# A change to a kernel

A Trainium2 kernel in raw Bass. Each change is traced through the code before it is run; then its result is given, and at the end why.

## The inputs

From the reference program:

~~~python
kernel_name = 'mk_macaron_d1_jaxref_r8_5de910'
_drawn_inputs = setup_inputs
def setup_inputs(seed: int=0):
    np.random.seed(seed)
    _w = jnp.asarray
    def _L0_attn_setup():
        import jax, jax.numpy as jnp
        import numpy as np
        BATCH, SEQ, D_MODEL, STATE_DIM = (8, 256, 128, 128)
        def _cayley_circulant_eigenvalues(a_params, n):
            half_n = n // 2
            a_full = jnp.zeros((n,), dtype=a_params.dtype)
            a_full = a_full.at[1:half_n].set(a_params[:half_n - 1])
            a_full = a_full.at[half_n + 1:].set(-a_params[:half_n - 1][::-1])
            omega = jnp.fft.fft(a_full).imag
            w2 = omega * omega
            denom = 1.0 + w2
            return ((1.0 - w2) / denom + 1j * (-2.0 * omega / denom)).astype(jnp.complex64)
        key = jax.random.key(seed)
        k1, k2, k3, k4 = jax.random.split(key, 4)
        u = jax.random.normal(k1, (BATCH, SEQ, D_MODEL), dtype=jnp.float32)
        a_params = jax.random.normal(k2, (STATE_DIM // 2,), dtype=jnp.float32) * 0.1
        B_w = jax.random.normal(k3, (STATE_DIM, D_MODEL), dtype=jnp.float32) / np.sqrt(D_MODEL).astype(np.float32)
        C_w = jax.random.normal(k4, (D_MODEL, STATE_DIM), dtype=jnp.float32) / np.sqrt(STATE_DIM).astype(np.float32)
        D = jnp.zeros((D_MODEL,), dtype=jnp.float32)
        return {'u': u, 'a_params': a_params, 'B_w': B_w, 'C_w': C_w, 'D': D}
    _L0_attn_in = _L0_attn_setup()
    def _L0_ffn_setup():
        import jax, jax.numpy as jnp
        import numpy as np
        B, S, D = (4, 256, 128)
        E = 8
        F = 512
        T = B * S
        CAP = 160
        key = jax.random.key(seed)
        k1, k2, k3, k4 = jax.random.split(key, 4)
        inputs = jax.random.normal(k1, (B, S, D), dtype=jnp.float32)
        gate_w = jax.random.normal(k2, (D, E), dtype=jnp.float32) / np.sqrt(D)
        w1 = jax.random.normal(k3, (E, D, F), dtype=jnp.float32) / np.sqrt(D)
        w2 = jax.random.normal(k4, (E, F, D), dtype=jnp.float32) / np.sqrt(F)
        return {'inputs': inputs, 'gate_w': gate_w, 'w1': w1, 'w2': w2}
    _L0_ffn_in = _L0_ffn_setup()
    _d = {'L0_attn_u': _L0_attn_in['u'], 'L0_attn_a_params': _L0_attn_in['a_params'], 'L0_attn_B_w': _L0_attn_in['B_w'], 'L0_attn_C_w': _L0_attn_in['C_w'], 'L0_attn_D': _L0_attn_in['D'], 'L0_ffn_gate_w': _L0_ffn_in['gate_w'], 'L0_ffn_w1': _L0_ffn_in['w1'], 'L0_ffn_w2': _L0_ffn_in['w2']}
    _x0 = _d['L0_attn_u']
    _d['L0_attn_u'] = jax.random.normal(jax.random.fold_in(jax.random.key(seed), 1), (8, 512, 128), dtype=_x0.dtype)
    del _x0
    return _d
def setup_inputs(seed=0):
    import zlib
    import numpy as np
    out = dict(_drawn_inputs(seed))
    spreads = {'L0_attn_D': (0.0, 0.8)}
    factors = {}
    for name, (base, spread) in spreads.items():
        noise = np.random.default_rng([zlib.crc32(name.encode()), seed]).standard_normal(out[name].shape)
        drawn = base * np.exp(spread * noise) if base else spread * noise
        out[name] = jnp.asarray(drawn.astype(out[name].dtype))
    for name, factor in factors.items():
        out[name] = (out[name] * factor).astype(out[name].dtype)
    return out
~~~

## The kernel

This version passes the check below. Parts that the changes do not touch are left out, as marked.

~~~python
import concourse.bass as bass
from concourse import mybir
from contextlib import ExitStack
def macaron_moe_ssm_kernel(nc, x_in, x_turned, a_params, b_w, c_w, c_w_turned, d_skip, gate_w, w1, w2,
                           const_center, const_early, const_late, out):
    F32, F16, BF16, I16, I32, U32 = (mybir.dt.float32, mybir.dt.float16, mybir.dt.bfloat16, mybir.dt.int16,
                                     mybir.dt.int32, mybir.dt.uint32)
    ALU, ACT, AX = mybir.AluOpType, mybir.ActivationFunctionType, mybir.AxisListType.X
    NB, SEQ, D = x_in.shape
    E, _, F = w1.shape
    P = 128
    T = NB * SEQ
    TB = SEQ // P
    NG = SEQ // TB
    PITCH = D + E
    NT = T // P
    CAP = 160
    SLOTS = E * CAP
    NS = SLOTS // P
    FC = F // P
    HC = FC // 2
    Q = 32
    SW = 64
    NSTRIP = SLOTS // SW
    PIECES = [[(0, NB)], [(0, NB // 2), (NB // 2, NB)]]
    LAST = NB - 1
    YW = 2 * E + 2 * PITCH
    TURNED = [(0, 4), (4, NB - 1)]
    HALF = NT // 2
    RANKS = [2, 6]
    SKIP = 2.0 * T
    EPS = 1e-5
    ctx = ExitStack()
    with ctx:
        def sb(name, shape, dt=F32):
            return ctx.enter_context(nc.sbuf_tensor(name, shape, dt))
        def sem(name):
            return ctx.enter_context(nc.semaphore(name))
        pair = [ctx.enter_context(nc.psum_tensor(f"pair{i}", [P, 1024], F32)) for i in range(4)]
        bank = [pair[i // 2][:, (i % 2) * 512:(i % 2 + 1) * 512] for i in range(8)]
# ... lines 41 to 44 left out
        def part(n):
            at[0] += n
            return ce[:, at[0] - n:at[0]]
        ident, sines = part(P), part(P)
        before_p, after_p = part(P), part(P)
# ... lines 50 to 57 left out
        place_no = sb("place_no", [P, SW, NT], I16)
        warm_in = sb("warm_in", [P, SEQ], BF16)
        ones_bf = sb("ones_bf", [P, P], BF16)
        restart = [[sb(f"restart{n}_{k}", [P, E, (b1 - b0) * TB], BF16) for k, (b0, b1) in enumerate(PIECES[n])]
# ... lines 62 to 69 left out
        gate_c = sb("gate_c", [P, Q])
        w1s = sb("w1s", [P, E, F])
        w2s = sb("w2s", [P, E, FC, D])
        xt = sb("xt", [P, T])
# ... lines 74 to 123 left out
        vt = sb("vt", [P, TB, P])
# ... lines 125 to 128 left out
        tab = sb("tab", [P, E + TB * PITCH])
# ... lines 130 to 147 left out
        x1_dram = nc.dram_tensor("x1_scratch", [T, D], F32, kind="Internal").ap()
        x_rows = x_in.rearrange("b s d -> (b s) d")
        out_rows = out.rearrange("b s d -> (b s) d")
        def tiles(rows, b):
            return rows[b * SEQ:(b + 1) * SEQ, :].rearrange("(p c) d -> p c d", c=TB)
# ... lines 153 to 157 left out
        d_xt = [sem(f"d_xt{b}") for b in range(NB)]
        d_x1 = [sem(f"d_x1_{b}") for b in range(NB)]
        d_fill = sem("d_fill")
        d_gather = [sem(f"d_gather{j}") for j in range(NS)]
# ... lines 162 to 167 left out
        xj_r, vt_ps, vt_sb, k_ps, k_sb, k0_sb, gate_parts, out_table, turns = (
            sem(n) for n in ("xj_r", "vt_ps", "vt_sb", "k_ps", "k_sb", "k0_sb", "gate_parts", "out_table", "turns"))
        logits = sem("logits")
        lgT_ps, lgT_sb = sem("lgT_ps"), sem("lgT_sb")
        def piece(n, k):
            return n * len(PIECES[0]) + k
        def hot_parts(n, k):
            t0, t1 = (b * TB for b in PIECES[n][k])
            return [(t0, (t0 + t1) // 2), ((t0 + t1) // 2, t1)]
        def parts_before(n, k):
            return sum(len(hot_parts(m, j)) for m in range(2) for j in range(len(PIECES[m])) if (m, j) < (n, k))
# ... lines 179 to 183 left out
        h_ps, h_sb, eo_ps, eo_sb, row_ps, row_sb = (sem(n) for n in ("h_ps", "h_sb", "eo_ps", "eo_sb", "row_ps",
                                                                     "row_sb"))
        svar, ssd_r, snb_r, u_r = (sem(n) for n in ("svar", "ssd_r", "snb_r", "u_r"))
        uT_ps, uT_sb, v_ps, va_r, z_r = (sem(n) for n in ("uT_ps", "uT_sb", "v_ps", "va_r", "z_r"))
# ... lines 188 to 190 left out
        def y_pair(b):
            return pair[b % 2][:, :].rearrange("p (h c) -> p h c", h=2)
        def y_copy(b):
            return yb[:, b % 2, :, E:E + 2 * PITCH].rearrange("p h (r c) -> p h r c", c=PITCH)
        first = bank[5][:, 256:256 + 2 * TB * E].rearrange("p (k r e) -> p k r e", k=2, e=E)
        def experts_before(j):
            return -(-(j + 1) * P // CAP)
        def tiles_before(e):
            return -(-(e + 1) * CAP // P)
        def steps(text):
            return [(word[0], int(word[1])) for word in text.split()]
        pe_steps = steps("i0 x1 i1 x2 u0 i2 d0 i3 u1 i4 l0 l1 u2 i5 d1 i6 i7 l2 l3 l4 l5 u3 i8 i9 d2 l6 l7 l8 l9 "
                         "u4 o0 o1 d3 u5 o2 o3 d4 o4 u6 o5 d5 u7 o6 d6 o7 d7 o8 o9")
        dve_steps = steps("i0 i1 i2 i3 i4 d0 i5 i6 i7 i8 d1 i9 d2 l0 f0 o0 o1 d3 p5 "
                          "o2 o3 d4 p6 o4 o5 d5 o6 d6 o7 d7 o8 o9")
        act_steps = steps("i0 i1 u0 i2 i3 u1 i4 u2 i5 i6 i7 u3 i8 i9 g0 e0 u4 u5 u6 u7")
        block = ctx.enter_context(nc.Block())
        @block.sync
        def _(sp):
            sp.dma_start(center[:, :], const_center).then_inc(d_center, 16)
            for b in range(NB):
                sp.dma_start(xt[:, b * SEQ:(b + 1) * SEQ], x_turned[:, b * SEQ:(b + 1) * SEQ]).then_inc(d_xt[b], 16)
            sp.dma_start(bw[:, :], b_w).then_inc(d_bw, 16)
            sp.dma_start(cw[:, :], c_w).then_inc(d_cw, 16)
            sp.dma_start(cwT[:, 0:D], c_w_turned).then_inc(d_cwT, 16)
            sp.dma_start(cl[:, :], const_late).then_inc(d_late, 16)
            for i in range(2):
                h = slice(i * E // 2, (i + 1) * E // 2)
                sp.dma_start(w1s[:, h, :], w1[h].rearrange("e d f -> d e f")).then_inc(d_w1[i], 16)
                for e in range(i * E // 2, (i + 1) * E // 2):
                    sp.dma_start(w2s[:, e, :, :], w2[e].rearrange("(c p) d -> p c d", p=P)).then_inc(d_w2[i], 16)
            sp.dma_start(x1_dram, x_rows).then_inc(d_fill, 16)
            sp.wait_ge(d_fill, 16)
            sp.wait_ge(d_scatter, 16 * NS)
            for b in range(NB):
                sp.dma_start(x1[:, b * TB:(b + 1) * TB, :], tiles(x1_dram, b)).then_inc(d_x1[b], 16)
            for b in range(NB):
                sp.wait_ge(x2_r, b + 1)
                sp.dma_start(tiles(out_rows, b), x2[:, b * TB:(b + 1) * TB, :]).then_inc(d_out, 16)
            sp.wait_ge(d_out, 16 * NB)
            sp.wait_ge(d_scatter, 16 * NS * 2)
        @block.gpsimd
        def _(pool):
            links = [0]
            def link(ins):
                links[0] += 1
                ins.then_inc(pool_chain, 1)
                pool.wait_ge(pool_chain, links[0])
            nc.gpsimd.memset(eps[:, :], EPS).then_inc(eps_set, 1)
            for n in range(2):
                for mask in restart[n]:
                    link(nc.gpsimd.memset(mask[:, :, :], 1.0))
                    nc.gpsimd.memset(mask[:, :, 0:1], 0.0)
            pool.wait_ge(d_early, 16)
            nc.gpsimd.tensor_copy(rev_bf[:, :], rev)
            nc.gpsimd.tensor_copy(before_bf[:, :], before_p)
# ... lines 247 to 250 left out
            nc.gpsimd.memset(xg[:, :, :], 0.0).then_inc(pool_set, 1)
            pool.wait_ge(gate_sb, 1)
            nc.gpsimd.tensor_copy(eye_gate[:, 0:D], ident)
            nc.gpsimd.tensor_copy(eye_gate[:, D:PITCH], gate_c[:, 0:E])
            nc.gpsimd.tensor_copy(tab[:, 0:E], gate_c[:, 0:E])
            nc.gpsimd.tensor_copy(tab0[:, PITCH:PITCH + E], gate_c[:, 0:E]).then_inc(gate_parts, 1)
            def gather(n):
                pool.wait_ge(indexed, n + 1)
                pool.wait_ge(pool_set, 3)
                if n == 1:
                    pool.wait_ge(d_out, 16 * NB)
                    pool.wait_ge(row_sb, NS)
                for j in range(NS):
                    pool.indirect_dma_start(xg[:, j, :], None, (x_rows, out_rows)[n],
                                            bass.IndirectOffsetOnAxis(ap=tok[:, j:j + 1], axis=0),
                                            bounds_check=T - 1, oob_is_err=False).then_inc(d_gather[j], 16)
            def scatter(n):
                if n == 0:
                    pool.wait_ge(d_fill, 16)
                for j in range(NS):
                    pool.wait_ge(row_sb, n * NS + j + 1)
                    pool.indirect_dma_start((x1_dram, out_rows)[n],
                                            bass.IndirectOffsetOnAxis(ap=tok[:, j:j + 1], axis=0),
                                            xnew[:, j, :], None,
                                            bounds_check=T - 1, oob_is_err=False).then_inc(d_scatter, 16)
            def first_tables():
                pool.wait_ge(out_table, 1)
                link(nc.gpsimd.memset(tg[:, :, :, :], 0.0))
                for k in range(TB):
                    nc.gpsimd.tensor_copy(tg[:, k, 0, k * E:].rearrange("p (j e) -> p j e", e=E),
                                          tab[:, E:E + PITCH * (TB - k)].rearrange("p (j c) -> p j c", c=PITCH)
                                          [:, :, D:PITCH])
                    ins = nc.gpsimd.tensor_copy(tg[:, k, 1, k * E:(k + 1) * E], gate_c[:, 0:E])
                ins.then_inc(first_table, 1)
            def turn_cosine(b):
                pool.wait_ge(z_r, b + 1)
                if b >= 1:
                    pool.wait_ge(state_r, b)
                nc.gpsimd.tensor_tensor(zc[:, :], z[:, 0:NG], ct[:, 0:NG], ALU.mult).then_inc(zc_r, 1)
            def add_back(b):
                pool.wait_ge(y_sb, b + 1)
                nc.gpsimd.tensor_tensor(x2[:, b * TB:(b + 1) * TB, :].rearrange("p (h r) d -> p h r d", h=2),
                                        y_copy(b)[:, :, :, 0:D],
                                        x1[:, b * TB:(b + 1) * TB, :].rearrange("p (h r) d -> p h r d", h=2),
                                        ALU.add).then_inc(x2_r, 1)
            gather(0)
            first_tables()
            scatter(0)
            pool.wait_ge(turns, 1)
            for i in range(NB):
                turn_cosine(i)
                if i >= 1:
                    add_back(i - 1)
            add_back(LAST)
            gather(1)
            scatter(1)
        @block.scalar
        def _(act):
            act.dma_start(gate[:, :], gate_w).then_inc(d_gate, 16)
            act.dma_start(ce[:, :], const_early).then_inc(d_early, 16)
            act.dma_start(par[:, :], a_params.rearrange("(n o) -> n o", o=1)).then_inc(d_par, 16)
            act.dma_start(dsk[:, :], d_skip.rearrange("(n o) -> n o", o=1)).then_inc(d_dsk, 16)
            act.wait_ge(eps_set, 1)
            nc.scalar.activation(table_load[:, 0:1], eps[:, 0:1], ACT.Sqrt)
            act.wait_ge(d_early, 16)
            nc.scalar.copy(place_no[:, :, :], iota_place.unsqueeze(2).broadcast_to([P, SW, NT])).then_inc(place_set, 1)
            for k, (b0, b1) in enumerate(TURNED):
                rows = (b1 - b0) * Q
                act.wait_ge(lgT_ps, k + 1)
                nc.scalar.copy(lgT[0:rows, k, :], bank[2 + k][0:rows, :]).then_inc(lgT_sb, 1)
            act.wait_ge(cg_ps, 1)
            nc.scalar.copy(cwT[:, D:D + E], bank[4][:, 0:E]).then_inc(cg_sb, 1)
            act.wait_ge(bh_ps, 1)
            nc.scalar.copy(xj[:, 0, :], bank[6][:, 0:D]).then_inc(x0_sb, 1)
            act.wait_ge(gh_ps, 1)
            nc.scalar.copy(gg[:, :, :], bank[4][:, 0:2 * PITCH].rearrange("p (k c) -> p k c", k=2)).then_inc(gg_sb, 1)
            def copy_w1(e):
                act.wait_ge(w1c_ps, e + 1)
                nc.scalar.copy(w1s[:, e, :], bank[e % 2][:, :]).then_inc(w1c_sb, 1)
            for e in range(E // 2):
                copy_w1(e)
            act.wait_ge(vt_ps, 1)
            nc.scalar.copy(vt[:, :, :], bank[5][:, :].rearrange("p (j f) -> p j f", j=TB)).then_inc(vt_sb, 1)
            act.wait_ge(k_ps, 1)
            nc.scalar.copy(tab[:, E + PITCH:E + 2 * PITCH], bank[4][:, PITCH:2 * PITCH])
            nc.scalar.copy(tab[:, E + 2 * PITCH:E + 4 * PITCH], bank[6][:, 0:2 * PITCH]).then_inc(k_sb, 1)
            for e in range(E // 2, E):
                copy_w1(e)
            def slots(n):
                def slot_in(j):
                    act.wait_ge(slotT_ps, n * NS + j + 1)
                    nc.scalar.copy(xcT[:, j * P:(j + 1) * P],
                                   bank[j % 2][:, 0:P]).then_inc(slotT_sb, 1)
                def relu(e):
                    for half in range(2):
                        act.wait_ge(h_ps, n * 2 * E + 2 * e + half + 1)
                        if e >= 2:
                            act.wait_ge(eo_ps, n * E + e - 1)
                        nc.scalar.activation(hT[:, e % 2, half * HC:(half + 1) * HC, :],
                                             bank[4 + half][:, 0:HC * CAP]
                                             .rearrange("p (c s) -> p c s", c=HC), ACT.Relu).then_inc(h_sb, 1)
                for kind, i in act_steps:
                    if kind == "i":
                        slot_in(i)
                    elif kind == "g":
                        act.wait_ge(rated, n * NS + NS)
                        nc.scalar.activation(gsd[:, :], gmv[:, :, 1], ACT.Sqrt, bias=eps[:, 0:1]).then_inc(gsd_r, 1)
                        nc.scalar.activation(table_load[:, 1:2], eps[:, 0:1], ACT.Exp)
                    elif kind == "e":
                        act.wait_ge(lg_r, n + 1)
                        nc.scalar.activation(pe_[:, :, :], lg[:, :, :], ACT.Exp).then_inc(pe_r, 1)
                    else:
                        relu(i)
            slots(0)
            def copy_y(b):
                act.wait_ge(y_ps, b + 1)
                if b >= 2:
                    act.wait_ge(x2_r, b - 1)
                    act.wait_ge(y_read, b - 1)
                nc.scalar.copy(yb[:, b % 2, :, :], y_pair(b)[:, :, 0:YW]).then_inc(y_sb, 1)
            def copy_uT(b):
                act.wait_ge(uT_ps, b + 1)
                if b >= 2:
                    act.wait_ge(lag_ps, b - 1)
                nc.scalar.copy(uT[:, b % 2, :], bank[4][:, :]).then_inc(uT_sb, 1)
            def deviation(b):
                act.wait_ge(svar, b + 1)
                if b >= 4:
                    act.wait_ge(y_read, b - 3)
                nc.scalar.activation(ssd[:, b % 4, :], smv[:, b % 2, :, 1], ACT.Sqrt, bias=eps[:, 0:1]).then_inc(ssd_r, 1)
            def normalise(b):
                act.wait_ge(snb_r, b + 1)
                if b >= 2:
                    act.wait_ge(uT_ps, b - 1)
                for c in range(TB):
                    ins = nc.scalar.activation(u[:, b % 2, c, :], x1[:, b * TB + c, :], ACT.Identity,
# ... lines 387 to 392 left out
            normalise(1)
            for i in range(NB):
                if i >= 1:
                    copy_y(i - 1)
                if i + 2 < NB:
                    deviation(i + 2)
                if i + 1 < NB:
                    copy_uT(i + 1)
                if i + 2 < NB:
                    normalise(i + 2)
            copy_y(LAST)
            slots(1)
        @block.vector
        def _(dve):
            links = [0]
            def link(ins):
                links[0] += 1
                ins.then_inc(dve_chain, 1)
                dve.wait_ge(dve_chain, links[0])
            V = nc.vector
# ... lines 413 to 415 left out
            dve.wait_ge(gate_ps, 1)
            V.tensor_copy(gate_c[:, 0:E], bank[5][:, 0:E]).then_inc(gate_sb, 1)
            def powers(c, s, first, last):
                for level in range(first, last):
                    m = 1 << level
                    V.tensor_scalar(tmp[:, 0, 0:m], s[:, 1:m + 1], s[:, m:m + 1], None, ALU.mult)
                    link(V.tensor_scalar(tmp[:, 1, 0:m], c[:, 1:m + 1], s[:, m:m + 1], None, ALU.mult))
                    V.scalar_tensor_tensor(c[:, m + 1:2 * m + 1], c[:, 1:m + 1], c[:, m:m + 1], tmp[:, 0, 0:m],
                                           ALU.mult, ALU.subtract)
                    link(V.scalar_tensor_tensor(s[:, m + 1:2 * m + 1], s[:, 1:m + 1], c[:, m:m + 1],
                                                tmp[:, 1, 0:m], ALU.mult, ALU.add))
# ... lines 427 to 441 left out
            def lagged_inputs():
                dve.wait_ge(x0_sb, 1)
                for k in range(1, TB):
                    ins = V.tensor_scalar(xj_part[:, k, :], bank[6][:, D:2 * D], s1[:, k:k + 1], None, ALU.mult)
                link(ins)
                for k in range(1, TB):
                    ins = V.scalar_tensor_tensor(xj[:, k, :], bank[6][:, 0:D], c1[:, k:k + 1], xj_part[:, k, :],
                                                 ALU.mult, ALU.subtract)
                ins.then_inc(xj_r, 1)
            def outward_tables():
                dve.wait_ge(gate_parts, 1)
                dve.wait_ge(d_dsk, 16)
                dve.wait_ge(k_sb, 1)
                link(V.scalar_tensor_tensor(tab[:, E:E + PITCH], eye_gate[:, :], dsk[:, 0:1], bank[4][:, 0:PITCH],
                                            ALU.mult, ALU.add))
                V.tensor_copy(tab0[:, 0:PITCH], tab[:, E:E + PITCH]).then_inc(k0_sb, 1)
                dve.wait_ge(gg_sb, 1)
                for k in range(TB - 1):
                    back = TB - 1 - k
                    ins = V.tensor_scalar(gt_part[:, k, :], gg[:, 1, :], s1[:, back:back + 1], None, ALU.mult)
                link(ins)
                for k in range(TB - 1):
                    back = TB - 1 - k
                    V.scalar_tensor_tensor(gt[:, k, :], gg[:, 0, :], c1[:, back:back + 1], gt_part[:, k, :],
                                           ALU.mult, ALU.subtract)
                ins = V.tensor_copy(gt[:, TB - 1, :], gg[:, 0, :])
                ins.then_inc(out_table, 1)
            def rate(logits_in, t0, wd):
                ts = slice(t0, t0 + wd)
                def by_batch(a):
                    return a.rearrange("p (b c) e -> p b c e", c=TB)
                link(V.reduce_max(top[:, ts].rearrange("p (b c) -> p b c", c=TB), logits_in, axis=AX))
                return V.tensor_tensor(by_batch(is_top[:, ts, :]), logits_in,
                                       by_batch(top[:, ts].unsqueeze(2).broadcast_to([P, wd, E])), ALU.is_equal)
            def choose(n, k, t0, wd):
                first = PIECES[n][k][0] * TB
                ts = slice(t0, t0 + wd)
                link(V.tensor_tensor(key[:, ts, :], is_top[:, ts, :],
                                     rev_bf[:, :].unsqueeze(1).broadcast_to([P, wd, E]), ALU.mult))
                link(V.reduce_max(top_key[:, ts], key[:, ts, :], axis=AX))
                return V.tensor_tensor(chosen[n][k][:, :, t0 - first:t0 - first + wd].rearrange("p e t -> p t e"),
                                       key[:, ts, :], top_key[:, ts].unsqueeze(2).broadcast_to([P, wd, E]), ALU.is_equal)
            def plain(a, wd):
                return a[:, 0:wd * E].rearrange("p (b c e) -> p b c e", c=TB, e=E)
            def mark(n, k, parts=(True, True)):
                b0, b1 = PIECES[n][k]
                if n == 0:
                    for g, (g0, g1_) in enumerate(TURNED):
                        dve.wait_ge(logits, g + 1)
                        nb = g1_ - g0
                        turned = bank[2 + g][:, 0:TB * nb * Q].rearrange("p (c b q) -> p b c q", b=nb, q=Q)
                        ins = rate(turned[:, :, :, 0:E], g0 * TB, nb * TB)
                        if g == 0:
                            link(ins)
                            choose(n, k, g0 * TB, nb * TB)
                    dve.wait_ge(logits, len(TURNED) + 1)
                    link(rate(plain(bank[1], TB), (NB - 1) * TB, TB))
                    t0 = TURNED[-1][0] * TB
                    link(choose(n, k, t0, NT - t0))
                else:
                    wd = (b1 - b0) * TB
                    if parts[0]:
                        dve.wait_ge(y_read, b1)
                        link(rate(lgs[:, b0 * TB:b1 * TB, :].rearrange("p (b c) e -> p b c e", c=TB), b0 * TB, wd))
                    if not parts[1]:
                        return
                    link(choose(n, k, b0 * TB, wd))
                count_up(n, k)
            def count_up(n, k):
                V.tensor_tensor_scan(counted[n][k][:, :, :].rearrange("p e t -> p (e t)"),
                                     restart[n][k][:, :, :].rearrange("p e t -> p (e t)"),
                                     chosen[n][k][:, :, :].rearrange("p e t -> p (e t)"), 0.0,
                                     ALU.mult, ALU.add).then_inc(marked, 1)
            def make_hot(n, k, parts=(True, True)):
                b0, b1 = PIECES[n][k]
                wd = (b1 - b0) * TB
                ts = slice(b0 * TB, b1 * TB)
                if parts[0]:
                    dve.wait_ge(ranked, piece(n, k) + 1)
                    if n == 0:
                        dve.wait_ge(pool_set, 2)
                        dve.wait_ge(place_set, 1)
                    rank = bank[RANKS[n]][:, 0:wd * E].rearrange("p (e t) -> p e t", e=E)
                    V.tensor_tensor(own_count[:, :, ts], rank, chosen[n][k][:, :, :], ALU.mult).then_inc(rank_read, 1)
                    dve.wait_ge(rank_read, piece(n, k) + 1)
                    link(V.reduce_sum(count[:, ts], own_count[:, :, ts].rearrange("p e t -> p t e"), axis=AX))
                    V.tensor_scalar(over[:, ts], count[:, ts], CAP + 0.5, SKIP, ALU.is_gt, ALU.mult)
                    link(V.scalar_tensor_tensor(slot_f[:, ts], top_key[:, ts], -float(CAP), count[:, ts],
                                                ALU.mult, ALU.add))
                    link(V.scalar_tensor_tensor(slot_i[:, ts], slot_f[:, ts], float(SLOTS - 1), over[:, ts],
                                                ALU.add, ALU.add))
                    V.tensor_scalar(split_i[:, 0, ts], slot_i[:, ts], SW - 1, None, ALU.bitwise_and)
                    link(V.tensor_scalar(split_i[:, 1, ts], slot_i[:, ts], SW.bit_length() - 1, None,
                                         ALU.logical_shift_right))
                if not parts[1]:
                    return
                link(V.tensor_tensor(hot_strip[:, :, ts], split_i[:, 1, ts].unsqueeze(1).broadcast_to([P, NSTRIP, wd]),
                                     strip_no[:, :, ts], ALU.is_equal))
                V.tensor_tensor(hot_tok[:, :, ts], hot_strip[:, :, ts],
                                token_half[:, ts].unsqueeze(1).broadcast_to([P, NSTRIP, wd]), ALU.mult)
                for t0, t1 in hot_parts(n, k):
                    V.tensor_tensor(hot_place[:, :, t0:t1],
                                    split_i[:, 0, t0:t1].unsqueeze(1).broadcast_to([P, SW, t1 - t0]),
                                    place_no[:, :, t0:t1], ALU.is_equal).then_inc(hot, 1)
            def index(n):
                code = bank[7][0:SW, 0:NSTRIP]
                dve.wait_ge(placed, n + 1)
                V.tensor_scalar(unfilled[:, :], code, 0.0, SKIP / (HALF * P), ALU.is_equal, ALU.mult)
                link(V.tensor_scalar(below[:, :], code, -1.0, -1.0, ALU.mult, ALU.add))
                V.scalar_tensor_tensor(tok_low[:, :], code, -1.0, below[:, :], ALU.add, ALU.max)
                link(V.scalar_tensor_tensor(tok_high[:, :], code, 0.0, unfilled[:, :], ALU.is_lt, ALU.add))
                if n == 1:
                    dve.wait_ge(d_scatter, 16 * NS)
                for r in range(P // SW):
                    ins = V.scalar_tensor_tensor(tok[r * SW:(r + 1) * SW, :], tok_high[:, r::P // SW], float(HALF * P),
                                                 tok_low[:, r::P // SW], ALU.mult, ALU.add)
                ins.then_inc(indexed, 1)
            def slots(n):
                def slot_in(j):
                    dve.wait_ge(d_gather[j], 16 * (n + 1))
                    link(V.bn_stats(gstat[:, j, :], xg[:, j, :]))
                    V.bn_aggr(gmv[:, j, :], gstat[:, j, :]).then_inc(rated, 1)
                def half_prob():
                    dve.wait_ge(gsd_r, n + 1)
                    link(V.reciprocal(grs[:, :], gsd[:, :]))
                    dve.wait_ge(slot_logits, n + 1)
                    link(V.tensor_tensor(lg[:, :, :], bank[2][:, 0:NS * E].rearrange("p (t e) -> p t e", e=E),
                                         grs[:, :].unsqueeze(2).broadcast_to([P, NS, E]), ALU.mult))
                    link(V.reduce_max(lgx[:, :], lg[:, :, :], axis=AX))
                    V.tensor_tensor(lg[:, :, :], lg[:, :, :], lgx[:, :].unsqueeze(2).broadcast_to([P, NS, E]),
                                    ALU.subtract).then_inc(lg_r, 1)
                def half_prob_end():
                    dve.wait_ge(pe_r, n + 1)
                    link(V.reduce_sum(psm[:, :], pe_[:, :, :], axis=AX))
                    link(V.reciprocal(prc[:, :], psm[:, :]))
                    link(V.scalar_tensor_tensor(gscale[:, :], grs[:, :], 0.5, prc[:, :], ALU.mult, ALU.mult))
                for kind, i in dve_steps:
                    if kind == "i":
                        slot_in(i)
                    elif kind == "l":
                        half_prob()
                    elif kind == "d":
                        dve.wait_ge(eo_ps, n * E + i + 1)
                        V.tensor_copy(eoT[:, i * CAP:(i + 1) * CAP], bank[6 + i % 2][:, 0:CAP]).then_inc(eo_sb, 1)
                    elif kind == "f":
                        half_prob_end()
                    elif kind == "p":
                        if n == 0:
                            powers(ct, st, i, i + 1)
                            if i + 1 == NG.bit_length() - 1:
                                V.memset(z[:, 0:1], 0.0).then_inc(turns, 1)
                    else:
                        dve.wait_ge(row_ps, n * NS + i + 1)
                        V.scalar_tensor_tensor(xnew[:, i, :], bank[2 + i % 2][:, 0:P],
                                               gscale[:, i:i + 1], xg[:, i, :], ALU.mult, ALU.add).then_inc(row_sb, 1)
            V.memset(c1[:, 0:1], 1.0)
            V.memset(s1[:, 0:1], 0.0)
            eigenvalues()
            dve.wait_ge(pool_set, 1)
            mark(0, 0)
            make_hot(0, 0)
            lagged_inputs()
            index(0)
            outward_tables()
            powers(ct, st, 0, 5)
            slots(0)
            def stats(b):
                dve.wait_ge(d_x1[b], 16)
                for c in range(TB):
                    ins = V.bn_stats(sstat[:, b % 2, c, :], x1[:, b * TB + c, :])
                link(ins)
                if b >= 2:
                    dve.wait_ge(ssd_r, b - 1)
                for c in range(TB):
                    ins = V.bn_aggr(smv[:, b % 2, c, :], sstat[:, b % 2, c, :])
                ins.then_inc(svar, 1)
# ... lines 618 to 626 left out
            def turn_back(b):
                dve.wait_ge(v_ps, b + 1)
                V.tensor_tensor(va[:, :], bank[5][:, 0:NG], ct[:, 0:NG], ALU.mult)
                for src, dst in halves:
                    ins = V.tensor_tensor(vb[dst, :], bank[5][src, 0:NG], st[src, 0:NG], ALU.mult)
                ins.then_inc(va_r, 1)
# ... lines 633 to 641 left out
            def turn_forth(b):
                dve.wait_ge(zs_r, b + 1)
                dve.wait_ge(zc_r, b + 1)
                if b >= 2:
                    dve.wait_ge(y_ps, b - 1)
                V.tensor_tensor(state[:, b % 2, :], zc[:, :], zs[:, :], ALU.add).then_inc(state_r, 1)
# ... lines 648 to 667 left out
            for i in range(NB):
# ... lines 669 to 673 left out
                if i >= 1:
                    gate_back(i - 1)
                if i + 2 < NB:
                    shift(i + 2)
                if i == NB // 2:
                    mark(1, 0, (True, False))
                if i == NB // 2 + 1:
                    mark(1, 0, (False, True))
                if i == NB // 2 + 2:
                    make_hot(1, 0)
            gate_first()
            mark(1, 1)
            make_hot(1, 1)
            index(1)
            slots(1)
        @block.tensor
        def _(pe):
            M = nc.tensor.matmul
            def keep_warm(n, to=4):
                for _ in range(n):
                    M(bank[to][:, :], ones_bf[:, :], warm_in[:, :], start=True, stop=True)
            pe.wait_ge(warm_set, 1)
            keep_warm(6)
            pe.wait_ge(d_center, 16)
            pe.wait_ge(d_gate, 16)
            M(bank[5][:, 0:E], center[:, :], gate[:, :], start=True, stop=True).then_inc(gate_ps, 1)
            keep_warm(2)
            pe.wait_ge(gate_sb, 1)
            def omega():
                pe.wait_ge(d_early, 16)
                pe.wait_ge(d_par, 16)
                M(bank[5][:, E:E + 1], sines[0:P // 2, :], par[:, :], start=True, stop=True).then_inc(omega_ps, 1)
            def gate_turned(k):
                for j, b in enumerate(range(*TURNED[k])):
                    pe.wait_ge(d_xt[b], 16)
                    ins = M(bank[2 + k][j * Q:(j + 1) * Q, :], gate_c[:, :], xt[:, b * SEQ:(b + 1) * SEQ],
                            start=True, stop=True)
                ins.then_inc(lgT_ps, 1)
            def turn_logits(k):
                rows = (TURNED[k][1] - TURNED[k][0]) * Q
                pe.wait_ge(lgT_sb, k + 1)
                for c in range(TB):
                    ins = nc.tensor.transpose(bank[2 + k][:, c * rows:(c + 1) * rows],
                                              lgT[0:rows, k, :].rearrange("q (p c) -> q c p", c=TB)[:, c, :],
                                              ident[0:rows, 0:rows])
                ins.then_inc(logits, 1)
            def gate_last():
                pe.wait_ge(d_xt[NB - 1], 16)
                for c in range(TB):
                    turned = xt[:, (NB - 1) * SEQ:NB * SEQ].rearrange("d (p c) -> d c p", c=TB)[:, c, :]
                    ins = M(bank[1][:, c * E:(c + 1) * E], turned, gate_c[:, 0:E], start=True, stop=True)
                ins.then_inc(logits, 1)
            def center_w1(e0, e1):
                for e in range(e0, e1):
                    if e % (E // 2) == 0:
                        pe.wait_ge(d_w1[e // (E // 2)], 16)
                    if e >= 2:
                        pe.wait_ge(w1c_sb, e - 1)
                    M(bank[e % 2][:, :], center[:, :], w1s[:, e, :], start=True, stop=True).then_inc(w1c_ps, 1)
            def rank(n, k):
                nb = PIECES[n][k][1] - PIECES[n][k][0]
                pe.wait_ge(marked, piece(n, k) + 1)
                if k >= 1:
                    pe.wait_ge(rank_read, piece(n, k - 1) + 1)
                flat = bank[RANKS[n]][:, 0:nb * TB * E]
                q = flat.rearrange("p (e b c) -> p e b c", e=E, c=TB)
                for before in range(k):
                    last = (PIECES[n][before][1] - PIECES[n][before][0]) * TB - 1
                    M(flat.rearrange("p (e t) -> p e t", e=E), ones_bf[:, :],
                      counted[n][before][:, :, last:last + 1].broadcast_to([P, E, nb * TB]),
                      start=(before == 0), stop=False)
                ends = counted[n][k][:, :, :].rearrange("p e (b c) -> p e b c", c=TB)[:, :, :, TB - 1:TB]
                M(q, before_bf[:, :], ends.broadcast_to([P, E, nb, TB]), start=(k == 0), stop=False)
                M(q[:, :, 1:nb, :], after_bf[:, :], ends[:, :, 0:nb - 1, :].broadcast_to([P, E, nb - 1, TB]),
                  start=False, stop=False)
                M(flat, ident_bf[:, :], counted[n][k][:, :, :].rearrange("p e t -> p (e t)"),
                  start=False, stop=True).then_inc(ranked, 1)
            def place(n, k):
                for part_no, (t0, t1) in enumerate(hot_parts(n, k)):
                    pe.wait_ge(hot, parts_before(n, k) + part_no + 1)
                    for t in range(t0, t1):
                        ins = M(bank[7][0:SW, 0:NSTRIP], hot_place[:, :, t], hot_tok[:, :, t],
                                start=(t == 0), stop=(t == NT - 1))
                if k == len(PIECES[n]) - 1:
                    ins.then_inc(placed, 1)
            def slots(n):
                for kind, i in pe_steps:
                    if kind == "x":
                        keep_warm(i)
                    elif kind == "i":
                        pe.wait_ge(d_gather[i], 16 * (n + 1))
                        if i >= 2:
                            pe.wait_ge(slotT_sb, n * NS + i - 1)
                        elif n == 0:
                            pe.wait_ge(w1c_sb, E)
                        nc.tensor.transpose(bank[i % 2][:, 0:P], xg[:, i, :], ident)\
                            .then_inc(slotT_ps, 1)
                    elif kind == "l":
                        pe.wait_ge(slotT_sb, n * NS + i + 1)
                        pe.wait_ge(indexed, n + 1)
                        ins = M(bank[2][:, i * E:(i + 1) * E], xcT[:, i * P:(i + 1) * P], gate_c[:, 0:E],
                                start=True, stop=True)
                        if i == NS - 1:
                            ins.then_inc(slot_logits, 1)
                    elif kind == "u":
                        pe.wait_ge(slotT_sb, n * NS + tiles_before(i))
                        for half in range(2):
                            if i >= 1:
                                pe.wait_ge(h_sb, n * 2 * E + 2 * (i - 1) + half + 1)
                            for c in range(HC):
                                ch = half * HC + c
                                ins = M(bank[4 + half][:, c * CAP:(c + 1) * CAP],
                                        w1s[:, i, ch * P:(ch + 1) * P], xcT[:, i * CAP:(i + 1) * CAP],
                                        start=True, stop=True)
                            ins.then_inc(h_ps, 1)
                    elif kind == "d":
                        if n == 0 and i % (E // 2) == 0:
                            pe.wait_ge(d_w2[i // (E // 2)], 16 * (E // 2))
                        pe.wait_ge(h_sb, n * 2 * E + 2 * i + 2)
                        if i >= 2:
                            pe.wait_ge(eo_sb, n * E + i - 1)
                        for c in range(FC):
                            ins = M(bank[6 + i % 2][:, 0:CAP], w2s[:, i, c, :], hT[:, i % 2, c, :],
                                    start=(c == 0), stop=(c == FC - 1))
                        ins.then_inc(eo_ps, 1)
                    else:
                        pe.wait_ge(eo_sb, n * E + min(E, experts_before(i)))
                        if i == 0:
                            pe.wait_ge(lg_r, n + 1)
                        if i >= 2:
                            pe.wait_ge(row_sb, n * NS + i - 1)
                        nc.tensor.transpose(bank[2 + i % 2][:, 0:P], eoT[:, i * P:(i + 1) * P], ident)\
                            .then_inc(row_ps, 1)
            gate_turned(0)
            omega()
            turn_logits(0)
            gate_turned(1)
            turn_logits(1)
            gate_last()
            pe.wait_ge(d_cw, 16)
            M(bank[4][:, 0:E], cw[:, :], gate_c[:, 0:E], start=True, stop=True).then_inc(cg_ps, 1)
            pe.wait_ge(d_late, 16)
            pe.wait_ge(d_bw, 16)
            M(bank[6][:, 0:D], basis_in[:, 0:P], bw[:, :], start=True, stop=True)
            M(bank[6][:, D:2 * D], basis_in[:, P:2 * P], bw[:, :], start=True, stop=True).then_inc(bh_ps, 1)
            pe.wait_ge(cg_sb, 1)
            pe.wait_ge(d_cwT, 16)
            M(bank[4][:, 0:PITCH], basis_out, cwT[:, :], start=True, stop=True)
            M(bank[4][:, PITCH:2 * PITCH], basis_turned, cwT[:, :], start=True, stop=True).then_inc(gh_ps, 1)
            pe.wait_ge(pool_set, 1)
            rank(0, 0)
            center_w1(0, E // 2)
            place(0, 0)
            pe.wait_ge(xj_r, 1)
            pe.wait_ge(x0_sb, 1)
            pe.wait_ge(gg_sb, 1)
            for k in range(TB):
                ins = nc.tensor.transpose(bank[5][:, k * P:(k + 1) * P], xj[:, k, :], ident)
            ins.then_inc(vt_ps, 1)
            for k in range(TB):
                at_ = k % 2 * PITCH
                ins = M(bank[4 + 2 * (k // 2)][:, at_:at_ + PITCH], xj[:, k, :], gg[:, 0, :], start=True, stop=True)
            ins.then_inc(k_ps, 1)
            center_w1(E // 2, E)
            pe.wait_ge(vt_sb, 1)
            pe.wait_ge(k0_sb, 1)
            keep_warm(4, 2)
            slots(0)
            def turn_u(b):
                pe.wait_ge(u_r, b + 1)
                if b >= 1:
                    pe.wait_ge(uT_sb, b)
                for c in range(TB):
                    ins = nc.tensor.transpose(bank[4][:, c * P:(c + 1) * P], u[:, b % 2, c, :], ident)
                ins.then_inc(uT_ps, 1)
            def group_sums(b):
                pe.wait_ge(uT_sb, b + 1)
                if b >= 1:
                    pe.wait_ge(va_r, b)
                for c in range(TB):
                    ins = M(bank[5][:, 0:NG], vt[:, TB - 1 - c, :],
                            uT[:, b % 2, c * P:(c + 1) * P], start=(c == 0), stop=(c == TB - 1))
                ins.then_inc(v_ps, 1)
            def within_pairs(b):
# ... lines 858 to 860 left out
                ut = [uT[:, b % 2, c * P:(c + 1) * P] for c in range(TB)]
                M(y[:, 0, 0:E + 2 * PITCH], ut[0], tab[:, 0:E + 2 * PITCH], start=True, stop=False,
                  skip_group_check=True)
                M(y[:, 1, E:E + 2 * PITCH], ut[0], tab[:, E + 2 * PITCH:E + 4 * PITCH], start=True, stop=False,
                  skip_group_check=True)
                M(y[:, 0, E + PITCH:2 * E + 2 * PITCH], ut[1], tab0[:, :], start=False, stop=False,
                  skip_group_check=True)
            def within_rest(b):
                y = y_pair(b)
                ut = [uT[:, b % 2, c * P:(c + 1) * P] for c in range(TB)]
                M(y[:, 1, E:E + 2 * PITCH], ut[1], tab[:, E + PITCH:E + 3 * PITCH], start=False, stop=False,
                  skip_group_check=True)
                M(y[:, 1, 0:E + 2 * PITCH], ut[2], tab[:, 0:E + 2 * PITCH], start=False, stop=False,
                  skip_group_check=True)
                M(y[:, 1, E + PITCH:2 * E + 2 * PITCH], ut[3], tab0[:, :], start=False, stop=False,
                  skip_group_check=True).then_inc(lag_ps, 1)
# ... lines 877 to 884 left out
            def gates_within(b):
                pe.wait_ge(first_table, 1)
                pe.wait_ge(va_r, b + 1)
                for k in range(TB):
                    M(bank[5][:, 256:256 + 2 * TB * E], uT[:, b % 2, k * P:(k + 1) * P],
                      tg[:, k, :, :].rearrange("p k c -> p (k c)"), start=(k == 0), stop=False, skip_group_check=True)
            def gates_carried(b):
                pe.wait_ge(state_r, b + 1)
                M(first[:, 0, :, :], state[:, b % 2, :], gt[:, :, D:PITCH], start=False, stop=True,
                  skip_group_check=True).then_inc(first_ps, 1)
            pe.wait_ge(row_sb, NS)
            pe.wait_ge(out_table, 1)
            keep_warm(24, 6)
            pe.wait_ge(d_x1[0], 16)
            keep_warm(14, 6)
            turn_u(0)
            for i in range(LAST):
                group_sums(i)
                if i >= 1:
                    read_out(i - 1)
                within_pairs(i)
                turn_u(i + 1)
                if i == NB // 2 + 2:
                    rank(1, 0)
                within_rest(i)
# ... lines 910 to 918 left out
            place(1, 1)
            keep_warm(14, 0)
            slots(1)
def shape_constants(np, P, E, SW, NSTRIP, NT):
    n = np.arange(P)
# ... lines 924 to 928 left out
    TB = 4
# ... lines 930 to 932 left out
    early = np.concatenate([
        eye, sines,
        (n[:, None] < n[None, :]).astype(float), (n[:, None] > n[None, :]).astype(float),
        np.tile(E - np.arange(E), (P, 1)), np.tile(np.arange(SW), (P, 1)), np.tile(np.arange(NSTRIP), (P, 1)),
# ... lines 937 to 947 left out
def kernel(**inputs):
# ... lines 949 to 951 left out
    ins = {n: np.ascontiguousarray(inputs[n]) for n in (
        "L0_attn_u", "L0_attn_a_params", "L0_attn_B_w", "L0_attn_C_w", "L0_attn_D", "L0_ffn_gate_w", "L0_ffn_w1", "L0_ffn_w2")}
# ... lines 954 to 962 left out
    args = [nc.dram_tensor(n, a.shape, mybir.dt.from_np(a.dtype), kind="ExternalInput").ap()
            for n, a in arrays.items()]
    out = nc.dram_tensor("out", shape, mybir.dt.float32, kind="ExternalOutput").ap()
# ... lines 966 to 969 left out
~~~

## The check

Each version is built for the chip and then run in the instruction-level simulator with its race detector on. The run must end, and the outputs must be finite and agree with the reference within bounds. A version can fail by a data race, a semaphore race, a deadlock, NaN or inf, wrong values, a read of memory that it has not written, or a refusal by the build. The simulator fills memory that was never written with NaN and refuses most reads of bytes that still belong to an earlier tile.

## Change 1, to the kernel above

~~~diff
--- before.py
+++ after.py
@@ -25,7 +25,7 @@
     PIECES = [[(0, NB)], [(0, NB // 2), (NB // 2, NB)]]
     LAST = NB - 1
     YW = 2 * E + 2 * PITCH
-    TURNED = [(0, 4), (4, NB - 1)]
+    TURNED = [(0, 4), (4, NB)]
     HALF = NT // 2
     RANKS = [2, 6]
     SKIP = 2.0 * T
@@ -219,6 +219,7 @@
                 sp.dma_start(w1s[:, h, :], w1[h].rearrange("e d f -> d e f")).then_inc(d_w1[i], 16)
                 for e in range(i * E // 2, (i + 1) * E // 2):
                     sp.dma_start(w2s[:, e, :, :], w2[e].rearrange("(c p) d -> p c d", p=P)).then_inc(d_w2[i], 16)
+            sp.wait_ge(d_gather[1], 16)
             sp.dma_start(x1_dram, x_rows).then_inc(d_fill, 16)
             sp.wait_ge(d_fill, 16)
             sp.wait_ge(d_scatter, 16 * NS)
@@ -294,8 +295,8 @@
                                         x1[:, b * TB:(b + 1) * TB, :].rearrange("p (h r) d -> p h r d", h=2),
                                         ALU.add).then_inc(x2_r, 1)
             gather(0)
+            scatter(0)
             first_tables()
-            scatter(0)
             pool.wait_ge(turns, 1)
             for i in range(NB):
                 turn_cosine(i)
@@ -327,14 +328,7 @@
             def copy_w1(e):
                 act.wait_ge(w1c_ps, e + 1)
                 nc.scalar.copy(w1s[:, e, :], bank[e % 2][:, :]).then_inc(w1c_sb, 1)
-            for e in range(E // 2):
-                copy_w1(e)
-            act.wait_ge(vt_ps, 1)
-            nc.scalar.copy(vt[:, :, :], bank[5][:, :].rearrange("p (j f) -> p j f", j=TB)).then_inc(vt_sb, 1)
-            act.wait_ge(k_ps, 1)
-            nc.scalar.copy(tab[:, E + PITCH:E + 2 * PITCH], bank[4][:, PITCH:2 * PITCH])
-            nc.scalar.copy(tab[:, E + 2 * PITCH:E + 4 * PITCH], bank[6][:, 0:2 * PITCH]).then_inc(k_sb, 1)
-            for e in range(E // 2, E):
+            for e in range(E):
                 copy_w1(e)
             def slots(n):
                 def slot_in(j):
@@ -362,6 +356,11 @@
                     else:
                         relu(i)
             slots(0)
+            act.wait_ge(vt_ps, 1)
+            nc.scalar.copy(vt[:, :, :], bank[5][:, :].rearrange("p (j f) -> p j f", j=TB)).then_inc(vt_sb, 1)
+            act.wait_ge(k_ps, 1)
+            nc.scalar.copy(tab[:, E + PITCH:E + 2 * PITCH], bank[4][:, PITCH:2 * PITCH])
+            nc.scalar.copy(tab[:, E + 2 * PITCH:E + 4 * PITCH], bank[6][:, 0:2 * PITCH]).then_inc(k_sb, 1)
             def copy_y(b):
                 act.wait_ge(y_ps, b + 1)
                 if b >= 2:
@@ -455,6 +454,7 @@
                 link(V.scalar_tensor_tensor(tab[:, E:E + PITCH], eye_gate[:, :], dsk[:, 0:1], bank[4][:, 0:PITCH],
                                             ALU.mult, ALU.add))
                 V.tensor_copy(tab0[:, 0:PITCH], tab[:, E:E + PITCH]).then_inc(k0_sb, 1)
+            def carried_table():
                 dve.wait_ge(gg_sb, 1)
                 for k in range(TB - 1):
                     back = TB - 1 - k
@@ -481,8 +481,6 @@
                 link(V.reduce_max(top_key[:, ts], key[:, ts, :], axis=AX))
                 return V.tensor_tensor(chosen[n][k][:, :, t0 - first:t0 - first + wd].rearrange("p e t -> p t e"),
                                        key[:, ts, :], top_key[:, ts].unsqueeze(2).broadcast_to([P, wd, E]), ALU.is_equal)
-            def plain(a, wd):
-                return a[:, 0:wd * E].rearrange("p (b c e) -> p b c e", c=TB, e=E)
             def mark(n, k, parts=(True, True)):
                 b0, b1 = PIECES[n][k]
                 if n == 0:
@@ -491,13 +489,9 @@
                         nb = g1_ - g0
                         turned = bank[2 + g][:, 0:TB * nb * Q].rearrange("p (c b q) -> p b c q", b=nb, q=Q)
                         ins = rate(turned[:, :, :, 0:E], g0 * TB, nb * TB)
-                        if g == 0:
-                            link(ins)
-                            choose(n, k, g0 * TB, nb * TB)
-                    dve.wait_ge(logits, len(TURNED) + 1)
-                    link(rate(plain(bank[1], TB), (NB - 1) * TB, TB))
-                    t0 = TURNED[-1][0] * TB
-                    link(choose(n, k, t0, NT - t0))
+                        link(ins)
+                        ins = choose(n, k, g0 * TB, nb * TB)
+                    link(ins)
                 else:
                     wd = (b1 - b0) * TB
                     if parts[0]:
@@ -602,9 +596,10 @@
             make_hot(0, 0)
             lagged_inputs()
             index(0)
-            outward_tables()
+            carried_table()
             powers(ct, st, 0, 5)
             slots(0)
+            outward_tables()
             def stats(b):
                 dve.wait_ge(d_x1[b], 16)
                 for c in range(TB):
@@ -705,6 +700,8 @@
                 M(bank[5][:, E:E + 1], sines[0:P // 2, :], par[:, :], start=True, stop=True).then_inc(omega_ps, 1)
             def gate_turned(k):
                 for j, b in enumerate(range(*TURNED[k])):
+                    if b == 1:
+                        omega()
                     pe.wait_ge(d_xt[b], 16)
                     ins = M(bank[2 + k][j * Q:(j + 1) * Q, :], gate_c[:, :], xt[:, b * SEQ:(b + 1) * SEQ],
                             start=True, stop=True)
@@ -716,12 +713,6 @@
                     ins = nc.tensor.transpose(bank[2 + k][:, c * rows:(c + 1) * rows],
                                               lgT[0:rows, k, :].rearrange("q (p c) -> q c p", c=TB)[:, c, :],
                                               ident[0:rows, 0:rows])
-                ins.then_inc(logits, 1)
-            def gate_last():
-                pe.wait_ge(d_xt[NB - 1], 16)
-                for c in range(TB):
-                    turned = xt[:, (NB - 1) * SEQ:NB * SEQ].rearrange("d (p c) -> d c p", c=TB)[:, c, :]
-                    ins = M(bank[1][:, c * E:(c + 1) * E], turned, gate_c[:, 0:E], start=True, stop=True)
                 ins.then_inc(logits, 1)
             def center_w1(e0, e1):
                 for e in range(e0, e1):
@@ -805,11 +796,9 @@
                         nc.tensor.transpose(bank[2 + i % 2][:, 0:P], eoT[:, i * P:(i + 1) * P], ident)\
                             .then_inc(row_ps, 1)
             gate_turned(0)
-            omega()
             turn_logits(0)
             gate_turned(1)
             turn_logits(1)
-            gate_last()
             pe.wait_ge(d_cw, 16)
             M(bank[4][:, 0:E], cw[:, :], gate_c[:, 0:E], start=True, stop=True).then_inc(cg_ps, 1)
             pe.wait_ge(d_late, 16)
@@ -824,6 +813,10 @@
             rank(0, 0)
             center_w1(0, E // 2)
             place(0, 0)
+            center_w1(E // 2, E)
+            keep_warm(4, 4)
+            slots(0)
+            pe.wait_ge(row_sb, NS)
             pe.wait_ge(xj_r, 1)
             pe.wait_ge(x0_sb, 1)
             pe.wait_ge(gg_sb, 1)
@@ -834,11 +827,6 @@
                 at_ = k % 2 * PITCH
                 ins = M(bank[4 + 2 * (k // 2)][:, at_:at_ + PITCH], xj[:, k, :], gg[:, 0, :], start=True, stop=True)
             ins.then_inc(k_ps, 1)
-            center_w1(E // 2, E)
-            pe.wait_ge(vt_sb, 1)
-            pe.wait_ge(k0_sb, 1)
-            keep_warm(4, 2)
-            slots(0)
             def turn_u(b):
                 pe.wait_ge(u_r, b + 1)
                 if b >= 1:
@@ -892,11 +880,12 @@
                 pe.wait_ge(state_r, b + 1)
                 M(first[:, 0, :, :], state[:, b % 2, :], gt[:, :, D:PITCH], start=False, stop=True,
                   skip_group_check=True).then_inc(first_ps, 1)
-            pe.wait_ge(row_sb, NS)
+            keep_warm(16, 7)
+            pe.wait_ge(d_x1[0], 16)
+            keep_warm(14, 7)
+            pe.wait_ge(vt_sb, 1)
+            pe.wait_ge(k0_sb, 1)
             pe.wait_ge(out_table, 1)
-            keep_warm(24, 6)
-            pe.wait_ge(d_x1[0], 16)
-            keep_warm(14, 6)
             turn_u(0)
             for i in range(LAST):
                 group_sums(i)
~~~

### Trace

1. The hunks in the diff's order.
 - `TURNED` second group becomes (4, 8): rows of `lgT`, columns of bank 3.
 - SP adds `sp.wait_ge(d_gather[1], 16)` before the `x1_dram` fill.
 - Pool: `scatter(0)` now precedes `first_tables()`.
 - ACT: eight `copy_w1` calls run together. The `vt` and `tab` copies (banks 5, 4, 6; `vt_sb`, `k_sb`) move after `slots(0)`.
 - DVE: `outward_tables` is split. The first half writes `tab`, `tab0` and increments `k0_sb`. The new `carried_table` writes `gt` and increments `out_table`.
 - DVE: `plain` and the bank 1 rating are removed; each group is rated and chosen in one loop.
 - DVE: `carried_table()` runs before `slots(0)`, `outward_tables()` after it.
 - PE: `omega()` moves inside `gate_turned` at b == 1, and `gate_last` is removed.
 - PE: `center_w1(4, 8)`, `keep_warm(4, 4)` and `slots(0)` come before the `xj` transposes and K matmuls. The later warming uses bank 7, and the waits on `vt_sb`, `k0_sb` and `out_table` stand before `turn_u(0)`.

2. Does the wider turned group fit? For k = 1, rows = 4·32 = 128, the size k = 0 already had. `gate_turned(1)` waits for `d_xt[4]` to `d_xt[7]`. The transposes fill 4·128 = 512 fp32 columns of bank 3, exactly 2 KiB. DVE waits `logits` 1 and 2, rates tiles 0..15 and 16..31, and links each rating before `choose`. `link(ins)` follows the last choose, then comes `count_up`. All 32 tiles are covered, and PE increments `logits` twice. This closes.

3. Is `omega()` called once, and is bank 5 safe? b == 1 occurs only in `TURNED[0]`. Its matmul writes bank 5 column E after `gate_sb` was waited on, so DVE's read of columns 0:E is over. The column remains until later work behind the gather. Part of `eigenvalues` is left out, but its place in the DVE order before `mark` is printed. Closed.

4. The new SP wait: `d_gather[1]` reaches 16 from `gather(0)`. Could the second gather's increment also meet it? `gather(1)` waits `d_out` ≥ 128, and SP issues those stores only after passing this wait. Pool's `gather(0)` does not depend on the fill. Neither a cycle nor ambiguity appears. `scatter(0)` itself waits for `d_fill`, so the fill cannot overwrite scattered rows.

5. PE's earlier `slots(0)`: are banks still being read?
 - Bank 4: ACT's `gg` copy reads columns 0:2·PITCH, and `keep_warm(4, 4)` overwrites them with the `gg_sb` wait now later. `center_w1` at e = 7 waits `w1c_sb` ≥ 6, and those copies follow the `gg` copy on ACT's strict FIFO. Closed.
 - Bank 6: DVE's `lagged_inputs` reads it and `d0` writes it. `d0` follows `i0`, which waits `d_gather[0]`; that needs `indexed`, incremented by DVE after `lagged_inputs`. Closed.
 - Bank 7: `index(0)` reads the code before `indexed`; `d1` comes after. Closed.
 - Banks 0 and 1: `i0` waits `w1c_sb` ≥ 8. Closed, and i1 sits behind it.

6. Progress of the delayed K work. PE waits `row_sb` ≥ 10 after `slots(0)`, then `xj_r`, `x0_sb`, `gg_sb`, all long met. It transposes into bank 5 and multiplies into banks 4 and 6. ACT finishes `slots(0)` without needing K, then takes `vt_ps` and `k_ps`. DVE finishes o9, enters `outward_tables` and waits `k_sb`, which ACT supplies. `k0_sb` releases PE. `xj` and `gg` are SBUF tensors that the printed slot steps do not write. No cycle.

7. Bank conflicts at the K copies. ACT reads bank 4 columns PITCH:2·PITCH, then bank 6 with `k_sb` on the later copy. DVE reads bank 4 only after `k_sb`. PE meanwhile warms bank 7, whose last reader (the d7 copy) precedes `row_sb` = 10. `turn_u(0)` writes bank 4 behind `k0_sb`. `group_sums(0)` writes bank 5 behind `vt_sb`. These close.

8. Who now promises `tab` to each reader? PE reads it in `within_pairs` and `within_rest` behind `k0_sb`, which follows `k_sb`: fine. Pool reads it too:
 `pool.wait_ge(out_table, 1)`, then `tab[:, E:E + PITCH * (TB - k)]`, columns D:PITCH, into `tg`.
 Before the change, `out_table` was incremented after DVE had waited `k_sb` and written `tab[:, E:E + PITCH]`, so that one wait covered all four blocks. Now the increment is the last line of `carried_table`, which waits only `gg_sb`, writes `gt`, and runs before `slots(0)`.

9. Could the new Pool order supply the missing edge? `scatter(0)` at j = 9 waits `row_sb` ≥ 10, which comes from DVE's last slot step. DVE's `outward_tables` begins only after that, and ACT's `tab` copies need `k_ps`, which PE produces only after the same `row_sb` ≥ 10. So after that count Pool goes forward at the same time as the writers. Its remaining instructions are one indirect DMA issue, the linked `tg` memset, and the met `out_table` wait. None names `k_sb` or `k0_sb`.

10. First trip of `first_tables`, k = 0: Pool reads the gate columns of all four blocks, `tab` E to E + 4·PITCH. Block 0 is DVE's `scalar_tensor_tensor`; block 1 is ACT's first `tab` copy; blocks 2 and 3 are its second. Trip k = 3 reads only block 0, still unordered. PE has four transposes and four matmuls to run before ACT can start, so Pool probably reads unwritten bytes. In either time order no semaphore separates read from write.

11. Is the damage used? `tg` feeds `gates_within`, guarded only by `first_table`, so unwritten values would reach the second layer's gates. Later `turns` waits on Pool come after `first_tables` and do not help.

12. Weighing: banks, DMA order and progress hold. The certain fault is Pool reading `tab` while the ACT and DVE writes are unordered with it, present on every schedule. The early read may instead show first as unwritten memory or NaN, but the race is the defect the detector should name. A data race on `tab` in SBUF is forecast.

Verdict before the run: it fails with a data race (chance of passing: 4 in 100).

### Result

The version read memory that it had not written, or went out of bounds.

~~~text
RuntimeError: Attempt to read data for sbuf tensor tab (id: 89) accessed memory that's partially uninitialized
~~~

## Trying a fix

Steps 8 to 10 found this fault: the tensor tab of the message is the one that Pool reads in first_tables. A repair must order that read after k_sb and the linked DVE write; k0_sb already promises both, so Pool should wait for it instead of out_table.

~~~diff
--- before.py
+++ after.py
@@ -276,5 +276,5 @@
                                             bounds_check=T - 1, oob_is_err=False).then_inc(d_scatter, 16)
             def first_tables():
-                pool.wait_ge(out_table, 1)
+                pool.wait_ge(k0_sb, 1)
                 link(nc.gpsimd.memset(tg[:, :, :, :], 0.0))
                 for k in range(TB):
~~~

DVE increments k0_sb once, after waiting for k_sb and after the link on its write of tab, so blocks 0 to 3 are written before Pool reads. The new wait closes no cycle: scatter(0) is issued before it, gate_parts came earlier, and the K matmuls on PE need only row_sb and older counts. PE keeps its own waits on k0_sb and out_table. A hidden fault in the moved bank uses or in left-out lines remains the smaller risk. Chance of passing: 88 in 100.

The patched version passed the check.

The pass confirms that moving Pool's one wait to `k0_sb` removes the early read and closes no cycle; the patched version was not run on a chip. The patch cures the fault and keeps every reordering of the change. What it gives up is any start of the `tg` work in `first_tables` before DVE finishes block 0 of `tab`, which correctness needs, and the copy to `tab0` that carries the increment, which Pool does not need. By the code, moving the `out_table` increment to the end of `outward_tables` should also mend it; no run tested that.

## Why change 1 failed

The deciding rule comes from the code: a wait covers only what precedes the increment it counts. Before the change, `out_table` was incremented after DVE's `k_sb` wait and its linked write of block 0, so one wait covered the writes of both engines. A chip could be harmed: the engines run in parallel and synchronise only through semaphores (the Trainium skill, "Trainium Architecture — The Big Picture"), so stale gate columns could enter `tg`.

The trace in hindsight. Steps 8 to 10 reached the cause; step 12 chose the wrong label. It says that "the race is the defect the detector should name", though step 10 had found that Pool "probably reads unwritten bytes". The check also refuses memory never written. With eight PE instructions ahead of the last ACT copies, against one DMA issue and a memset on Pool, the unwritten read was the event likely to be met first and should have been forecast.

Step 3 holds: the `gate_sb` wait ends DVE's read of bank 5 before `omega()` writes column E. Step 5 closes bank 1 as "i1 sits behind it", which holds because PE issues i0 with the `w1c_sb` wait first. Step 7 credits `row_sb` for the d7 reader of bank 7, correct by DVE order. The patched version passed, so the check met no second fault.

To carry over. When a function that ends in a semaphore increment is split and its halves move apart, list every waiter on that semaphore and check that each buffer it reads is still written before the increment, or before another count that the waiter also waits for. If neither holds and the waiter will probably reach its read before the buffer's first write, forecast an unwritten read rather than a race.
